# A change to a kernel

A Trainium2 kernel in raw Bass. Each change is traced through the code before it is run; then its result is given, and at the end why.

## The inputs

From the reference program:

~~~python
kernel_name = 'mk_decoder_postln_d1_seqx_r4_1eff5d'
~~~

The reference program's inputs, by name, type and shape:

~~~text
x: float32 [64, 256, 256]
ctx_1024: float32 [64, 120, 256]
L0_attn_W_in: float32 [1064, 256]
L0_attn_conv_w: float32 [544, 1, 4]
L0_attn_conv_b: float32 [544]
L0_attn_dt_bias: float32 [8]
L0_attn_A_log: float32 [8]
L0_attn_D: float32 [8]
L0_attn_norm_w: float32 [512]
L0_attn_W_out: float32 [256, 512]
L0_xattn_ln_m_w: float32 [256]
L0_xattn_ln_m_b: float32 [256]
L0_xattn_ln_l_w: float32 [256]
L0_xattn_ln_l_b: float32 [256]
L0_xattn_Wq: float32 [256, 512]
L0_xattn_Wkv: float32 [256, 1024]
L0_xattn_Wout: float32 [512, 256]
L0_ffn_cn_w1: float32 [256, 256]
L0_ffn_cn_b1: float32 [256]
L0_ffn_cn_w2: float32 [256, 128]
L0_ffn_cn_b2: float32 [128]
L0_ffn_cn_w3: float32 [128, 64]
L0_ffn_cn_b3: float32 [64]
L0_ffn_cn_w4: float32 [64, 1]
L0_ffn_cn_b4: float32 [1]
L0_ffn_gc_w1: float32 [256, 128]
L0_ffn_gc_b1: float32 [128]
L0_ffn_gc_w2: float32 [128, 64]
L0_ffn_gc_b2: float32 [64]
L0_ffn_gc_w3: float32 [64, 1]
L0_ffn_gc_b3: float32 [1]
L0_ffn_adaptive_range: float32 [1]
~~~

## The kernel

This version passes the check below. Parts that the changes do not touch are left out, as marked.

~~~python
from functools import partial
class Token:
    def __init__(self, sem, value):
        self.sem, self.value = sem, value
class Lane:
    def __init__(self, program, stage, engine, sem):
        self.program, self.stage, self.engine, self.sem, self.count = program, stage, engine, sem, 0
    def __call__(self, build, *args, after=(), signal=True, by=1, sem=None, ns=None, table=None, **kw):
        if sem is None and signal:
            self.count += by
            done = Token(self.sem, self.count)
        else:
            done = sem
        self.program.append((self.stage, self.engine, [t for t in after if t], partial(build, *args, **kw),
                             done, by, ns or duration(self.engine, args, kw), table))
        return done
class Stage:
    def __init__(self, program, name, sems):
        self.pe, self.act, self.dve, self.pool, self.sp = (
            Lane(program, name, e, s) for e, s in zip(("pe", "act", "dve", "pool", "sp"), sems))
def duration(engine, args, kw):
    shapes = [tuple(a.shape) for a in list(args) + list(kw.values()) if hasattr(a, "shape")]
# ... lines 23 to 42 left out
    def __init__(self, ap):
        self.ap, self.freed = ap, []
class Ring:
    def __init__(self, banks):
        self.banks, self.n = banks, 0
    def next(self):
        self.n += 1
        return self.banks[(self.n - 1) % len(self.banks)]
def order(program):
    HOP, SWITCH = 100, 1300
# ... lines 53 to 64 left out
    def when(t):
        for value, time in reached.get(id(t.sem), ()):
            if value >= t.value:
                return time
        return None
# ... lines 70 to 94 left out
        stage, engine, after, build, done, by, ns, table = program[i]
# ... lines 96 to 121 left out
ROW_B, ROW_DT, ROW_C, TAIL = 0, 32, 64, 80
def decoder_layer(nc, x, xT, ctx_in, par_in, w_in, w_out, wq, wkv, wo, cw1, cw2, cw3, cw4, gw1, gw2, gw3, out):
# ... lines 124 to 126 left out
    ALU, ACT, AX = mybir.AluOpType, mybir.ActivationFunctionType, mybir.AxisListType
    NSEQ, L, D = x.shape
    J = ctx_in.shape[1]
    P = 128
    KT = D // P
    TT = L // P
    H, HD, NS = 8, 64, 16
    DI = H * HD
    CT = DI // P
    NK = J + L
    JT = [(0, J)] + [(J + P * t, P) for t in range(TT)]
    TRI = L + P
    EPS = 1e-5
# ... lines 140 to 142 left out
    with es:
        def sb(name, shape, dt=F32):
            return es.enter_context(nc.sbuf_tensor(name, shape, dt))
        def sem(name):
            return es.enter_context(nc.semaphore(name))
        par = sb("par", [P, NPAR])
        def prm(name, i=0, rows=slice(0, P)):
            a = cols[name][0] + i
            return par[rows, a:a + 1]
        WIN = 2 * DI + TAIL
        w_in_hi, w_in_lo = sb("w_in_hi", [P, KT, WIN], F32R), sb("w_in_lo", [P, KT, WIN], F32R)
        wq_hi, wq_lo = sb("wq_hi", [P, KT, DI], F32R), sb("wq_lo", [P, KT, DI], F32R)
        wkv_hi, wkv_lo = sb("wkv_hi", [P, KT, 2 * DI], F32R), sb("wkv_lo", [P, KT, 2 * DI], F32R)
        w_out_sb, wo_sb = sb("w_out_sb", [P, CT, D]), sb("wo_sb", [P, CT, D])
        cw1_sb, cw2_sb = sb("cw1_sb", [P, KT, D]), sb("cw2_sb", [P, KT, P])
        cw3_sb, cw4_sb = sb("cw3_sb", [P, HD]), sb("cw4_sb", [P, 1])
        cw4_row = sb("cw4_row", [P, P])
        gw1_sb, gw2_sb = sb("gw1_sb", [P, KT, P]), sb("gw2_sb", [P, HD])
        gw3_sb, gw3_row = sb("gw3_sb", [P, 1]), sb("gw3_row", [P, P])
        ident, ones = sb("ident", [P, P]), sb("ones", [P, L])
# ... lines 163 to 165 left out
        minus_half = sb("minus_half", [P, TT])
        half_b4, half_g3 = sb("half_b4", [P, 1]), sb("half_g3", [P, 1])
        sign = sb("sign", [P, 1])
        tf_gain, gf_gain, c_base = sb("tf_gain", [P, 1]), sb("gf_gain", [P, 1]), sb("c_base", [P, 1])
        xT_sb, x_sb = sb("xT_sb", [P, 2, KT, L]), sb("x_sb", [P, 2, TT, D])
        ctx_sb = sb("ctx_sb", [P, 2, D])
        out_sb = sb("out_sb", [P, 2, TT, D])
        x_hi, x_lo = sb("x_hi", [P, KT, L], F32R), sb("x_lo", [P, KT, L], F32R)
        u, th = sb("u", [P, CT + 1, L]), sb("th", [P, CT + 1, L])
        xc, gate = sb("xc", [P, CT, L]), sb("gate", [P, CT, L])
        Bz, Cz = sb("Bz", [P, L]), sb("Cz", [P, L])
        dt_a, dt_e = sb("dt_a", [P, L]), sb("dt_e", [P, L])
# ... lines 178 to 181 left out
        G = sb("G", [P, TRI])
        Lm = sb("Lm", [P, H, TRI])
        xdt = sb("xdt", [P, TT, DI])
        g = sb("g", [P, CT, L])
        yD, sq = u[:, 0:CT, :], th[:, 0:CT, :]
        ms, rms = sb("ms", [P, TT]), sb("rms", [P, TT])
        x1_pre, x1 = sb("x1_pre", [P, TT, D]), sb("x1", [P, 2, TT, D])
        ctx_n, x1_n = sb("ctx_n", [P, D]), sb("x1_n", [P, TT, D])
        kv, kv_hi, kv_lo = sb("kv", [P, KT, NK]), sb("kv_hi", [P, KT, NK], F32R), sb("kv_lo", [P, KT, NK], F32R)
        qT = sb("qT", [P, CT, L])
        kz = sb("kz", [P, H, NK])
        V = sb("V", [P, len(JT), DI])
        NP = 4
        prob, psum_row, prow_inv = sb("prob", [P, NP, NK]), sb("psum_row", [P, NP]), sb("prow_inv", [P, NP])
        nmax = sb("nmax", [P, NP])
        probT = sb("probT", [P, NP, len(JT), L])
        oT = sb("oT", [P, CT, L])
        x2 = sb("x2", [P, TT, D])
        x2T = sb("x2T", [P, 2, KT, L])
        x2sum = sb("x2sum", [P, 2, KT])
        f_cur = sb("f_cur", [P, 2, KT, L])
        h1, h2, h3 = sb("h1", [P, KT, L]), sb("h2", [P, L]), sb("h3", [P, L])
        t4, cpl, tw = sb("t4", [P, L]), sb("cpl", [P, L]), sb("tw", [P, KT, L])
        g1, g2, tg = sb("g1", [P, 1]), sb("g2", [P, 1]), sb("tg", [P, 1])
        f_sum = tw
# ... lines 207 to 210 left out
                    sb(f"rs_{n}", [P, TT])) for n in ("mix", "ctx", "lat", "att", "ffn")}
        banks = [Bank(es.enter_context(nc.psum_tensor(f"bank{i}", [P, 512], F32))) for i in range(8)]
        ring_a, ring_b, ring_c = Ring(banks[0:2]), Ring(banks[2:5]), Ring(banks[5:8])
        program = []
        def stage(name):
            return Stage(program, name, [sem(f"{name}_{e}") for e in ("pe", "act", "dve", "pool", "sp")])
        S = stage("setup")
        M, MS, MD, MY = stage("mixer"), stage("mixer_silu"), stage("mixer_decay"), stage("mixer_y")
        X, XS, XN, XT, XV = (stage("attn"), stage("attn_scores"), stage("attn_norm"), stage("attn_turn"),
                             stage("attn_values"))
        F, LD, ST = stage("ffn"), stage("load"), stage("store")
        s_par, s_w = sem("s_par"), sem("s_w")
        s_x, s_ctx, s_out = ([sem(f"{n}{i}") for i in range(2)] for n in ("s_x", "s_ctx", "s_out"))
        mm, tr = nc.tensor.matmul, nc.tensor.transpose
        act = nc.scalar.activation
        ts, tt, stt, cp = (nc.vector.tensor_scalar, nc.vector.tensor_tensor,
                           nc.vector.scalar_tensor_tensor, nc.vector.tensor_copy)
        pts, ptt = nc.gpsimd.tensor_scalar, nc.gpsimd.tensor_tensor
        T = {}
        def tok(name, s):
            return T.get((name, s))
        loaded = [0]
        def load_w(dst, src):
            loaded[0] += 16
            return LD.sp(nc.sync.dma_start, dst, src, sem=Token(s_w, loaded[0]), by=16)
# ... lines 236 to 242 left out
        def load_ctx(s):
            i, k = s % 2, s // 2 + 1
            T["ctx_in", s] = LD.sp(nc.sync.dma_start, ctx_sb[0:J, i, :], ctx_in[s], by=16, sem=Token(s_ctx[i], 16 * k),
                                   after=[tok("ctx_used", s - 2)])
        load_w(w_raw[:, :, :], w_in.rearrange("(k p) n -> p k n", p=P))
        load_seq(0)
        for dst, src in ((wq_raw[:, :, :], wq.rearrange("(k p) n -> p k n", p=P)),
                         (wkv_raw[:, :, :], wkv.rearrange("(k p) n -> p k n", p=P)),
                         (w_out_sb[:, :, :], w_out.rearrange("(k p) n -> p k n", p=P)),
                         (wo_sb[:, :, :], wo.rearrange("(k p) n -> p k n", p=P)),
                         (cw1_sb[:, :, :], cw1.rearrange("(k p) n -> p k n", p=P)),
                         (cw2_sb[:, :, :], cw2.rearrange("(k p) n -> p k n", p=P)),
# ... lines 255 to 264 left out
        for c0 in (0, L):
# ... lines 266 to 303 left out
        def norm_stats(st, name, src, rows, ntile, after):
            stats, mv, ve, rs = stat[name]
            for i in range(ntile):
                t = st.dve(nc.vector.bn_stats, stats[0:rows, i, :], src[i], after=after)
            for i in range(ntile):
                t = st.dve(nc.vector.bn_aggr, mv[0:rows, i, :], stats[0:rows, i, :], after=[t])
            t = st.pool(pts, ve[0:rows, 0:ntile], mv[0:rows, 0:ntile, 1], EPS, None, ALU.add, after=[t])
            t = st.pool(ptt, rs[0:rows, 0:ntile], ve[0:rows, 0:ntile], minus_half[0:rows, 0:ntile], ALU.pow, after=[t])
            return t, [mv[0:rows, i, 0:1] for i in range(ntile)], [rs[0:rows, i:i + 1] for i in range(ntile)]
        def product3(st, dst, w_hi, w_lo, x_hi_, x_lo_, after, x_is_rhs=True):
            n = 0
            for k in range(KT):
                for w_, x_ in ((w_hi[k], x_hi_[k]), (w_lo[k], x_hi_[k]), (w_hi[k], x_lo_[k])):
                    a, b = (w_, x_) if x_is_rhs else (x_, w_)
                    n += 1
                    t = st.pe(mm, dst, a, b, start=n == 1, stop=n == 3 * KT, signal=n == 3 * KT,
                              after=after if n == 1 else ())
            return t
        def project(dst, c0, n, after):
            return product3(M, dst, [w_in_hi[:, k, c0:c0 + n] for k in range(KT)],
                            [w_in_lo[:, k, c0:c0 + n] for k in range(KT)],
                            [x_hi[:, k, :] for k in range(KT)], [x_lo[:, k, :] for k in range(KT)], after)
        def conv(s, src, c, rows, ready_):
            return M.act(act, u[0:rows, c, :], src, ACT.Identity, scale=prm("conv_w", 4 * c + 3, slice(0, rows)),
                         bias=prm("conv_b", c, slice(0, rows)), after=[ready_, tok("conv", s - 1), tok("g", s - 1)])
        def taps(src, c, rows, after):
            for d in (1, 2, 3):
                after = [M.dve(stt, u[0:rows, c, d:L], src[:, 0:L - d], prm("conv_w", 4 * c + 3 - d, slice(0, rows)),
                               u[0:rows, c, d:L], ALU.mult, ALU.add, after=after)]
            return after[0]
        def mixer_head(s):
            i = s % 2
            hi_ok = M.act(act, x_hi[:, :, :], xT_sb[:, i, :, :], ACT.Copy,
                          after=[tok("x_in", s), tok("in_proj", s - 1)])
            lo_ok = M.dve(tt, x_lo[:, :, :], xT_sb[:, i, :, :], x_hi[:, :, :].bitcast(F32), ALU.subtract, after=[hi_ok])
            T["xT_used", s] = lo_ok
            T["x_split", s] = [hi_ok, lo_ok]
            b = ring_c.next()
            p_ok = project(b.ap[0:TAIL, 0:L], 2 * DI, TAIL, b.freed + T["setup"] + [hi_ok, lo_ok])
            c_ok = conv(s, b.ap[0:TAIL, 0:L], CT, TAIL, p_ok)
            u_ok = taps(b.ap[0:TAIL, 0:L], CT, TAIL, [c_ok])
            a_ok = M.dve(ts, dt_a[ROW_DT:ROW_DT + H, :], b.ap[ROW_DT:ROW_DT + H, 0:L],
                         prm("dt_bias", 0, slice(ROW_DT, ROW_DT + H)), None, ALU.add,
                         after=[p_ok, tok("dt", s - 1)])
            T["dt_a", s] = a_ok
            b.freed = [a_ok]
            t_ok = MS.act(act, th[0:TAIL, CT, :], u[0:TAIL, CT, :], ACT.Tanh, after=[u_ok, tok("BC", s - 1)])
            MS.dve(stt, Bz[0:NS, :], th[0:NS, CT, :], 1.0, u[0:NS, CT, :], ALU.add, ALU.mult,
                  after=[t_ok, tok("CB", s - 1)])
            T["BC", s] = MS.dve(stt, Cz[0:NS, :], th[ROW_C:ROW_C + NS, CT, :], 1.0, u[ROW_C:ROW_C + NS, CT, :],
                               ALU.add, ALU.mult)
        def mixer_front(s):
            for j in range(CT // 2):
                b = ring_a.next()
                aps = [b.ap[:, 0:L], b.ap[:, L:2 * L]]
                after = b.freed + T["x_split", s]
                for e in range(2):
                    p_ok = project(aps[e], (2 * j + e) * P, P, after)
                    after = []
                c_ok = [conv(s, aps[e], 2 * j + e, P, p_ok) for e in range(2)]
                u_ok = [taps(aps[e], 2 * j + e, P, c_ok) for e in range(2)]
                b.freed = [u_ok[1]]
                t_ok = MS.act(act, th[:, 2 * j:2 * j + 2, :], u[:, 2 * j:2 * j + 2, :], ACT.Tanh, after=u_ok + [tok("ms", s - 1)])
                T["xc", s] = MS.dve(stt, xc[:, 2 * j:2 * j + 2, :], th[:, 2 * j:2 * j + 2, :], 1.0,
                                   u[:, 2 * j:2 * j + 2, :], ALU.add, ALU.mult, after=[t_ok, tok("xc_used", s - 1)])
            T["conv", s] = T["xc", s]
        def mixer_softplus(s):
            r = slice(ROW_DT, ROW_DT + H)
            n_ok = M.dve(stt, dt_e[r, :], dt_a[r, :], -1.0, dt_a[r, :], ALU.mult, ALU.min, after=[T["dt_a", s]])
            e_ok = M.act(act, dt_e[r, :], dt_e[r, :], ACT.Exp, table="exp", after=[n_ok])
            l_ok = M.act(act, dt_e[r, :], dt_e[r, :], ACT.Ln, table="ln", bias=ones[r, 0:1], after=[e_ok])
            T["ln", s] = l_ok
        def mixer_cum(s):
            r = slice(ROW_DT, ROW_DT + H)
            d_ok = M.dve(stt, dc[r, :], dt_a[r, :], 0.0, dt_e[r, :], ALU.max, ALU.add,
                         after=[T["ln", s], tok("dc_used", s - 1)])
            T["dt", s] = d_ok
            a_ok = M.dve(ts, dt_e[r, :], dc[r, :], a_neg[r, :], None, ALU.mult, after=[d_ok])
            c_ok = M.dve(nc.vector.tensor_tensor_scan, dc[0:H, :], ones[r, :], dt_e[r, :], 0.0, ALU.mult, ALU.add,
                         after=[a_ok])
            t = M.pool(pts, c_parts[0:H, :], dc[0:H, :], 1.0, None, ALU.mult, after=[c_ok, tok("parts_used", s - 1)])
            t = M.pool(ptt, c_rest[0:H, :], dc[0:H, :], c_parts[0:H, :], ALU.subtract, after=[t])
            t = M.pool(pts, c_mid[0:H, :], c_rest[0:H, :], 1.0, None, ALU.mult, after=[t])
            M.dve(cp, c_parts[32:32 + H, :], c_rest[0:H, :], after=[t])
            T["parts", s] = M.dve(tt, c_parts[64:64 + H, :], c_rest[0:H, :], c_mid[0:H, :], ALU.subtract)
            T["cum", s] = c_ok
        def mixer_back(s):
            for j in range(CT // 2):
                b = ring_c.next()
                after = b.freed
                for e in range(2):
                    p_ok = project(b.ap[:, e * L:(e + 1) * L], DI + (2 * j + e) * P, P, after)
                    after = []
                flat = b.ap[:, :].rearrange("p (e t) -> p e t", e=2)
                t_ok = MS.act(act, th[:, 2 * j:2 * j + 2, :], flat, ACT.Tanh, after=[p_ok, T["xc", s]])
                g_ok = MS.dve(stt, gate[:, 2 * j:2 * j + 2, :], th[:, 2 * j:2 * j + 2, :], 1.0, flat, ALU.add, ALU.mult,
                             after=[t_ok, tok("gate_used", s - 1)])
                b.freed = [g_ok]
            T["gate", s] = g_ok
            T["in_proj", s] = p_ok
            b = ring_c.next()
            for i in range(TT):
                t = M.pe(tr, b.ap[:, i * 64:i * 64 + 40], dc[0:40, i * P:(i + 1) * P], ident[0:40, 0:40],
# ... lines 407 to 443 left out
            def y_pair(q, lm_ok):
# ... lines 445 to 452 left out
                y_ok = MY.dve(stt, yD[:, q, :], xc[:, q, :], prm("D", q), b.ap[:, 0:L], ALU.mult, ALU.add,
                             after=[t])
                b.freed = [y_ok]
                T["xc_used", s] = y_ok
                g_ok = MY.pool(ptt, g[:, q, :], yD[:, q, :], gate[:, q, :], ALU.mult,
                              after=[y_ok, tok("gate", s), tok("out_proj", s - 1)])
                T["gate_used", s] = T["g", s] = g_ok
                return g_ok, MY.act(act, sq[:, q, :], g[:, q, :], ACT.Square, after=[g_ok, tok("gate", s)])
            lm_ok = {}
            for q in range(CT + 2):
# ... lines 463 to 490 left out
            n_t, mean, rstd = norm_stats(M, "mix", [x1_pre[:, i, :] for i in range(TT)], P, TT, [t])
            for i in range(TT):
                t = M.dve(ts, x1[:, s % 2, i, :], x1_pre[:, i, :], mean[i], rstd[i], ALU.subtract, ALU.mult,
                          after=[n_t, tok("x1_used", s - 2)])
            T["x1", s] = t
            n_t, mean, rstd = norm_stats(M, "lat", [x1[:, s % 2, i, :] for i in range(TT)], P, TT, [T["x1", s]])
            for i in range(TT):
                t = M.dve(ts, x1_n[:, i, :], x1[:, s % 2, i, :], mean[i], rstd[i], ALU.subtract, ALU.mult,
                          after=[n_t, tok("x1T", s - 1)])
            T["x1_n", s] = t
        def attn_context(s):
            i2 = s % 2
            n_t, mean, rstd = norm_stats(X, "ctx", [ctx_sb[0:J, i2, :]], J, 1, [tok("ctx_in", s)])
            t = X.dve(ts, ctx_n[0:J, :], ctx_sb[0:J, i2, :], mean[0], rstd[0], ALU.subtract, ALU.mult,
                      after=[n_t, tok("ctxT", s - 1)])
            T["ctx_used", s] = t
            b = ring_b.next()
            for k in range(KT):
                c_ok = X.pe(tr, b.ap[:, k * J:(k + 1) * J], ctx_n[0:J, k * P:(k + 1) * P], ident[0:J, 0:J],
                            after=b.freed + [t] + T["setup"])
            T["ctxT", s] = c_ok
            for k in range(KT):
                kv_c = X.act(act, kv[:, k, 0:J], b.ap[:, k * J:(k + 1) * J], ACT.Identity, scale=prm("ln_m_w", k),
                             bias=prm("ln_m_b", k), after=[c_ok, tok("kv_used", s - 1)])
            b.freed = [kv_c]
            T["kv_c", s] = kv_c
# ... lines 517 to 570 left out
        def attn_back(s):
            NU, LAG = H * TT, 3
# ... lines 573 to 617 left out
            for n in range(NU + LAG + 2):
# ... lines 619 to 622 left out
                if n - LAG - 1 >= 0 and (n - LAG - 1) % 4 == 3:
                    o_ok = values((n - LAG - 1) // 4)
            b = ring_b.next()
            for i in range(TT):
                for c in range(CT):
                    t = XV.pe(mm, b.ap[:, i * D:(i + 1) * D], oT[:, c, i * P:(i + 1) * P], wo_sb[:, c, :], start=c == 0,
                             stop=c == CT - 1, signal=c == CT - 1, after=b.freed + [o_ok] if i == 0 and c == 0 else ())
            T["wo", s] = t
            t = XV.dve(tt, x2[:, :, :], b.ap[:, :].rearrange("p (i d) -> p i d", i=TT), x1[:, s % 2, :, :], ALU.add,
                      after=[t, tok("x2T_pe", s - 1)])
            b.freed = [t]
            T["x1_used", s] = t
            T["x2_pre", s] = t
        def ffn(s):
            i2 = s % 2
            n_t, mean, rstd = norm_stats(F, "att", [x2[:, i, :] for i in range(TT)], P, TT, [T["x2_pre", s]])
            for i in range(TT):
                t = F.dve(ts, x2[:, i, :], x2[:, i, :], mean[i], rstd[i], ALU.subtract, ALU.mult,
                          after=[n_t, tok("x2T_pe", s - 1)])
            b = ring_c.next()
            for k in range(KT):
                for i in range(TT):
                    t_ok = F.pe(tr, b.ap[:, k * L + i * P:k * L + (i + 1) * P], x2[:, i, k * P:(k + 1) * P], ident[:, :],
                                after=b.freed + [t])
            T["x2T_pe", s] = t_ok
            for k in range(KT):
                t = F.act(act, x2T[:, s % 2, k, :], b.ap[:, k * L:(k + 1) * L], ACT.Copy,
                          accum_out=x2sum[:, s % 2, k:k + 1], after=[t_ok, tok("x2T_used", s - 2)])
            b.freed = [t]
            T["x2T", s] = t
            ready_ = T["x2T", s]
            def glob():
                b = ring_c.next()
                for k in range(KT):
                    t = F.pe(mm, b.ap[:, 0:1], gw1_sb[:, k, :], x2sum[:, i2, k:k + 1], start=k == 0, stop=k == KT - 1,
                             signal=k == KT - 1, after=b.freed + [ready_])
                t = F.act(act, g1[:, :], b.ap[:, 0:1], ACT.Gelu, table="gelu", bias=prm("gc_b1"), scale=1.0 / L,
                          after=[t, tok("g1_used", s - 1)])
                b.freed = [t]
                yield
                b = ring_c.next()
                t = F.pe(mm, b.ap[0:HD, 0:1], gw2_sb[:, :], g1[:, :], start=True, stop=True, after=b.freed + [t])
                T["g1_used", s] = t
                t = F.act(act, g2[0:HD, :], b.ap[0:HD, 0:1], ACT.Gelu, table="gelu", bias=prm("gc_b2", 0, slice(0, HD)),
                          after=[t, tok("g2_used", s - 1)])
                b.freed = [t]
                yield
                b = ring_c.next()
                t = F.pe(mm, b.ap[:, 0:1], gw3_row[:, :], g2[:, :], start=True, stop=True, after=b.freed + [t])
                T["g2_used", s] = t
                t = F.act(act, tg[:, :], b.ap[:, 0:1], ACT.Tanh, bias=half_g3[:, :], scale=0.5, after=[t, tok("base", s - 1)])
                b.freed = [t]
                T["base", s] = F.dve(stt, c_cyc[:, :], tg[:, :], gf_gain[:, :], c_base[:, :], ALU.mult, ALU.add,
                                     after=[t, tok("cycles", s - 1)])
            gen = glob()
            cur = x2T[:, i2, :, :]
            for cyc in range(3):
                b = ring_c.next()
                for m in range(KT):
                    for k in range(KT):
                        t = F.pe(mm, b.ap[:, m * L:(m + 1) * L], cw1_sb[:, k, m * P:(m + 1) * P], cur[:, k, :],
                                 start=k == 0, stop=k == KT - 1, signal=k == KT - 1,
                                 after=b.freed + [ready_] if m == 0 and k == 0 else ())
                for m in range(KT):
                    a = F.act(act, h1[:, m, :], b.ap[:, m * L:(m + 1) * L], ACT.Gelu, table="gelu", bias=prm("cn_b1", m), after=[t])
                b.freed = [a]
                if cyc == 0:
                    next(gen)
                b = ring_c.next()
                for k in range(KT):
                    t = F.pe(mm, b.ap[:, 0:L], cw2_sb[:, k, :], h1[:, k, :], start=k == 0, stop=k == KT - 1,
                             signal=k == KT - 1, after=b.freed + [a] if k == 0 else ())
                a = F.act(act, h2[:, :], b.ap[:, 0:L], ACT.Gelu, table="gelu", bias=prm("cn_b2"), after=[t])
                b.freed = [a]
                if cyc == 0:
                    next(gen)
                b = ring_c.next()
                t = F.pe(mm, b.ap[0:HD, 0:L], cw3_sb[:, :], h2[:, :], start=True, stop=True, after=b.freed + [a])
                a = F.act(act, h3[0:HD, :], b.ap[0:HD, 0:L], ACT.Gelu, table="gelu", bias=prm("cn_b3", 0, slice(0, HD)), after=[t])
                b.freed = [a]
                for _ in gen if cyc == 0 else ():
                    pass
                b = ring_c.next()
                t = F.pe(mm, b.ap[:, 0:L], cw4_row[:, :], h3[:, :], start=True, stop=True, after=b.freed + [a])
                a = F.act(act, t4[:, :], b.ap[:, 0:L], ACT.Tanh, bias=half_b4[:, :], scale=0.5, after=[t])
                b.freed = [a]
                c_ok = F.dve(ts, cpl[:, :], t4[:, :], tf_gain[:, :], c_cyc[:, :], ALU.mult, ALU.add, after=[a, T["base", s]])
                w_ok = F.dve(tt, tw[:, :, :], cur, cpl[:, :].unsqueeze(1).broadcast_to([P, KT, L]), ALU.mult, after=[c_ok])
                nxt = f_cur[:, cyc % 2, :, :]
                F.dve(tt, nxt[:, 0, :], cur[:, 0, :], tw[:, 1, :], ALU.add, after=[w_ok, tok("fsum", s - 1)])
                ready_ = F.dve(tt, nxt[:, 1, :], cur[:, 1, :], tw[:, 0, :], ALU.subtract)
                cur = nxt
            T["cycles", s] = c_ok
            f_ok = F.dve(tt, f_sum[:, :, :], cur, x2T[:, i2, :, :], ALU.add, after=[ready_, tok("fsumT", s - 1)])
            T["fsum", s] = T["x2T_used", s] = f_ok
            b = ring_c.next()
            for i in range(TT):
                for k in range(KT):
                    t = F.pe(tr, b.ap[:, i * D + k * P:i * D + (k + 1) * P], f_sum[:, k, i * P:(i + 1) * P], ident[:, :],
                             after=b.freed + [f_ok])
            T["fsumT", s] = t
            n_t, mean, rstd = norm_stats(F, "ffn", [b.ap[:, i * D:(i + 1) * D] for i in range(TT)], P, TT, [t])
            stored = Token(s_out[i2], 16 * (s // 2)) if s >= 2 else None
            for i in range(TT):
                t = F.dve(ts, out_sb[:, i2, i, :], b.ap[:, i * D:(i + 1) * D], mean[i], rstd[i], ALU.subtract, ALU.mult,
                          after=[n_t, stored])
            b.freed = [t]
            ST.sp(nc.sync.dma_start, out[s].rearrange("(i p) d -> p i d", p=P), out_sb[:, i2, :, :], by=16,
                  sem=Token(s_out[i2], 16 * (s // 2 + 1)), after=[t])
        c_cyc = sb("c_cyc", [P, 1])
        mixer_head(0)
        mixer_softplus(0)
        for p in range(NSEQ + 2):
# ... lines 736 to 746 left out
            if 1 <= p <= NSEQ:
                attn_back(p - 1)
            if p < NSEQ:
                attn_context(p)
                mixer_back(p)
            if p + 1 < NSEQ:
                mixer_head(p + 1)
                mixer_softplus(p + 1)
        queues = order(program)
        def play(name, engine):
            passed = {}
            for _, _, after, build, done, by, _, _ in queues[name]:
# ... lines 759 to 766 left out
                if done is not None:
                    ins.then_inc(done.sem, by)
        block = es.enter_context(nc.Block())
        @block.tensor
        def _(e):
            play("pe", e)
        @block.scalar
        def _(e):
            play("act", e)
        @block.vector
        def _(e):
            play("dve", e)
        @block.gpsimd
        def _(e):
            play("pool", e)
        @block.sync
        def _(e):
            play("sp", e)
            for i in range(2):
                n = (NSEQ + 1 - i) // 2
                if n:
                    e.wait_ge(s_out[i], 16 * n)
def kernel(**inputs):
    import numpy as np
# ... lines 791 to 794 left out
    P, DI, NS, H, HD = 128, 512, 16, 8, 64
# ... lines 796 to 837 left out
    dram = [nc.dram_tensor(f"in_{k}", v.shape, mybir.dt.float32, kind="ExternalInput").ap() for k, v in arrays.items()]
    result = nc.dram_tensor("result", x.shape, mybir.dt.float32, kind="ExternalOutput").ap()
# ... lines 840 to 843 left out
~~~

## The check

Each version is built for the chip and then run in the instruction-level simulator with its race detector on. The run must end, and the outputs must be finite and agree with the reference within bounds. A version can fail by a data race, a semaphore race, a deadlock, NaN or inf, wrong values, a read of memory that it has not written, or a refusal by the build. The simulator fills memory that was never written with NaN and refuses most reads of bytes that still belong to an earlier tile.

## Change 1, to the kernel above

~~~diff
--- before.py
+++ after.py
@@ -1,4 +1,5 @@
 from functools import partial
+from itertools import zip_longest
 class Token:
     def __init__(self, sem, value):
         self.sem, self.value = sem, value
@@ -183,7 +184,7 @@
         Lm = sb("Lm", [P, H, TRI])
         xdt = sb("xdt", [P, TT, DI])
         g = sb("g", [P, CT, L])
-        yD, sq = u[:, 0:CT, :], th[:, 0:CT, :]
+        yD, sq = xc, gate
         ms, rms = sb("ms", [P, TT]), sb("rms", [P, TT])
         x1_pre, x1 = sb("x1_pre", [P, TT, D]), sb("x1", [P, 2, TT, D])
         ctx_n, x1_n = sb("ctx_n", [P, D]), sb("x1_n", [P, TT, D])
@@ -197,9 +198,9 @@
         probT = sb("probT", [P, NP, len(JT), L])
         oT = sb("oT", [P, CT, L])
         x2 = sb("x2", [P, TT, D])
-        x2T = sb("x2T", [P, 2, KT, L])
-        x2sum = sb("x2sum", [P, 2, KT])
-        f_cur = sb("f_cur", [P, 2, KT, L])
+        x2T = sb("x2T", [P, KT, L])
+        x2sum = sb("x2sum", [P, KT, TT])
+        f_cur = sb("f_cur", [P, KT, L])
         h1, h2, h3 = sb("h1", [P, KT, L]), sb("h2", [P, L]), sb("h3", [P, L])
         t4, cpl, tw = sb("t4", [P, L]), sb("cpl", [P, L]), sb("tw", [P, KT, L])
         g1, g2, tg = sb("g1", [P, 1]), sb("g2", [P, 1]), sb("tg", [P, 1])
@@ -215,10 +216,11 @@
         def stage(name):
             return Stage(program, name, [sem(f"{name}_{e}") for e in ("pe", "act", "dve", "pool", "sp")])
         S = stage("setup")
-        M, MS, MD, MY = stage("mixer"), stage("mixer_silu"), stage("mixer_decay"), stage("mixer_y")
+        I, M, MS, MD, MY = stage("mixer_in"), stage("mixer"), stage("mixer_silu"), stage("mixer_decay"), stage("mixer_y")
         X, XS, XN, XT, XV = (stage("attn"), stage("attn_scores"), stage("attn_norm"), stage("attn_turn"),
                              stage("attn_values"))
-        F, LD, ST = stage("ffn"), stage("load"), stage("store")
+        F = [stage(f"ffn{i}") for i in range(TT)]
+        LD, ST = stage("load"), stage("store")
         s_par, s_w = sem("s_par"), sem("s_w")
         s_x, s_ctx, s_out = ([sem(f"{n}{i}") for i in range(2)] for n in ("s_x", "s_ctx", "s_out"))
         mm, tr = nc.tensor.matmul, nc.tensor.transpose
@@ -301,15 +303,17 @@
         w_ready = dv(ts, gw3_row[0:HD, :], ones[0:HD, 0:P], gw3_sb[0:HD, :], None, ALU.mult)
         ready = [w_ready] + consts
         T["setup"] = ready
-        def norm_stats(st, name, src, rows, ntile, after):
+        def norm_stats(st, name, src, rows, after, first=0):
             stats, mv, ve, rs = stat[name]
-            for i in range(ntile):
-                t = st.dve(nc.vector.bn_stats, stats[0:rows, i, :], src[i], after=after)
-            for i in range(ntile):
+            tiles = range(first, first + len(src))
+            c = slice(first, first + len(src))
+            for i, a in zip(tiles, src):
+                t = st.dve(nc.vector.bn_stats, stats[0:rows, i, :], a, after=after)
+            for i in tiles:
                 t = st.dve(nc.vector.bn_aggr, mv[0:rows, i, :], stats[0:rows, i, :], after=[t])
-            t = st.pool(pts, ve[0:rows, 0:ntile], mv[0:rows, 0:ntile, 1], EPS, None, ALU.add, after=[t])
-            t = st.pool(ptt, rs[0:rows, 0:ntile], ve[0:rows, 0:ntile], minus_half[0:rows, 0:ntile], ALU.pow, after=[t])
-            return t, [mv[0:rows, i, 0:1] for i in range(ntile)], [rs[0:rows, i:i + 1] for i in range(ntile)]
+            t = st.pool(pts, ve[0:rows, c], mv[0:rows, c, 1], EPS, None, ALU.add, after=[t])
+            t = st.pool(ptt, rs[0:rows, c], ve[0:rows, c], minus_half[0:rows, c], ALU.pow, after=[t])
+            return t, [mv[0:rows, i, 0:1] for i in tiles], [rs[0:rows, i:i + 1] for i in tiles]
         def product3(st, dst, w_hi, w_lo, x_hi_, x_lo_, after, x_is_rhs=True):
             n = 0
             for k in range(KT):
@@ -320,29 +324,29 @@
                               after=after if n == 1 else ())
             return t
         def project(dst, c0, n, after):
-            return product3(M, dst, [w_in_hi[:, k, c0:c0 + n] for k in range(KT)],
+            return product3(I, dst, [w_in_hi[:, k, c0:c0 + n] for k in range(KT)],
                             [w_in_lo[:, k, c0:c0 + n] for k in range(KT)],
                             [x_hi[:, k, :] for k in range(KT)], [x_lo[:, k, :] for k in range(KT)], after)
         def conv(s, src, c, rows, ready_):
-            return M.act(act, u[0:rows, c, :], src, ACT.Identity, scale=prm("conv_w", 4 * c + 3, slice(0, rows)),
-                         bias=prm("conv_b", c, slice(0, rows)), after=[ready_, tok("conv", s - 1), tok("g", s - 1)])
+            return I.act(act, u[0:rows, c, :], src, ACT.Identity, scale=prm("conv_w", 4 * c + 3, slice(0, rows)),
+                         bias=prm("conv_b", c, slice(0, rows)), after=[ready_, tok("conv", s - 1)])
         def taps(src, c, rows, after):
             for d in (1, 2, 3):
-                after = [M.dve(stt, u[0:rows, c, d:L], src[:, 0:L - d], prm("conv_w", 4 * c + 3 - d, slice(0, rows)),
+                after = [I.dve(stt, u[0:rows, c, d:L], src[:, 0:L - d], prm("conv_w", 4 * c + 3 - d, slice(0, rows)),
                                u[0:rows, c, d:L], ALU.mult, ALU.add, after=after)]
             return after[0]
         def mixer_head(s):
             i = s % 2
-            hi_ok = M.act(act, x_hi[:, :, :], xT_sb[:, i, :, :], ACT.Copy,
+            hi_ok = I.act(act, x_hi[:, :, :], xT_sb[:, i, :, :], ACT.Copy,
                           after=[tok("x_in", s), tok("in_proj", s - 1)])
-            lo_ok = M.dve(tt, x_lo[:, :, :], xT_sb[:, i, :, :], x_hi[:, :, :].bitcast(F32), ALU.subtract, after=[hi_ok])
+            lo_ok = I.dve(tt, x_lo[:, :, :], xT_sb[:, i, :, :], x_hi[:, :, :].bitcast(F32), ALU.subtract, after=[hi_ok])
             T["xT_used", s] = lo_ok
             T["x_split", s] = [hi_ok, lo_ok]
             b = ring_c.next()
             p_ok = project(b.ap[0:TAIL, 0:L], 2 * DI, TAIL, b.freed + T["setup"] + [hi_ok, lo_ok])
             c_ok = conv(s, b.ap[0:TAIL, 0:L], CT, TAIL, p_ok)
             u_ok = taps(b.ap[0:TAIL, 0:L], CT, TAIL, [c_ok])
-            a_ok = M.dve(ts, dt_a[ROW_DT:ROW_DT + H, :], b.ap[ROW_DT:ROW_DT + H, 0:L],
+            a_ok = I.dve(ts, dt_a[ROW_DT:ROW_DT + H, :], b.ap[ROW_DT:ROW_DT + H, 0:L],
                          prm("dt_bias", 0, slice(ROW_DT, ROW_DT + H)), None, ALU.add,
                          after=[p_ok, tok("dt", s - 1)])
             T["dt_a", s] = a_ok
@@ -354,7 +358,7 @@
                                ALU.add, ALU.mult)
         def mixer_front(s):
             for j in range(CT // 2):
-                b = ring_a.next()
+                b = ring_c.next()
                 aps = [b.ap[:, 0:L], b.ap[:, L:2 * L]]
                 after = b.freed + T["x_split", s]
                 for e in range(2):
@@ -363,10 +367,23 @@
                 c_ok = [conv(s, aps[e], 2 * j + e, P, p_ok) for e in range(2)]
                 u_ok = [taps(aps[e], 2 * j + e, P, c_ok) for e in range(2)]
                 b.freed = [u_ok[1]]
-                t_ok = MS.act(act, th[:, 2 * j:2 * j + 2, :], u[:, 2 * j:2 * j + 2, :], ACT.Tanh, after=u_ok + [tok("ms", s - 1)])
+                t_ok = MS.act(act, th[:, 2 * j:2 * j + 2, :], u[:, 2 * j:2 * j + 2, :], ACT.Tanh, after=u_ok + [tok("gate", s - 1)])
                 T["xc", s] = MS.dve(stt, xc[:, 2 * j:2 * j + 2, :], th[:, 2 * j:2 * j + 2, :], 1.0,
                                    u[:, 2 * j:2 * j + 2, :], ALU.add, ALU.mult, after=[t_ok, tok("xc_used", s - 1)])
             T["conv", s] = T["xc", s]
+            for j in range(CT // 2):
+                b = ring_c.next()
+                after = b.freed
+                for e in range(2):
+                    p_ok = project(b.ap[:, e * L:(e + 1) * L], DI + (2 * j + e) * P, P, after)
+                    after = []
+                flat = b.ap[:, :].rearrange("p (e t) -> p e t", e=2)
+                t_ok = MS.act(act, th[:, 2 * j:2 * j + 2, :], flat, ACT.Tanh, after=[p_ok, T["xc", s]])
+                g_ok = MS.dve(stt, gate[:, 2 * j:2 * j + 2, :], th[:, 2 * j:2 * j + 2, :], 1.0, flat, ALU.add, ALU.mult,
+                             after=[t_ok, tok("ms", s - 1)])
+                b.freed = [g_ok]
+            T["gate", s] = g_ok
+            T["in_proj", s] = p_ok
         def mixer_softplus(s):
             r = slice(ROW_DT, ROW_DT + H)
             n_ok = M.dve(stt, dt_e[r, :], dt_a[r, :], -1.0, dt_a[r, :], ALU.mult, ALU.min, after=[T["dt_a", s]])
@@ -388,19 +405,6 @@
             T["parts", s] = M.dve(tt, c_parts[64:64 + H, :], c_rest[0:H, :], c_mid[0:H, :], ALU.subtract)
             T["cum", s] = c_ok
         def mixer_back(s):
-            for j in range(CT // 2):
-                b = ring_c.next()
-                after = b.freed
-                for e in range(2):
-                    p_ok = project(b.ap[:, e * L:(e + 1) * L], DI + (2 * j + e) * P, P, after)
-                    after = []
-                flat = b.ap[:, :].rearrange("p (e t) -> p e t", e=2)
-                t_ok = MS.act(act, th[:, 2 * j:2 * j + 2, :], flat, ACT.Tanh, after=[p_ok, T["xc", s]])
-                g_ok = MS.dve(stt, gate[:, 2 * j:2 * j + 2, :], th[:, 2 * j:2 * j + 2, :], 1.0, flat, ALU.add, ALU.mult,
-                             after=[t_ok, tok("gate_used", s - 1)])
-                b.freed = [g_ok]
-            T["gate", s] = g_ok
-            T["in_proj", s] = p_ok
             b = ring_c.next()
             for i in range(TT):
                 t = M.pe(tr, b.ap[:, i * 64:i * 64 + 40], dc[0:40, i * P:(i + 1) * P], ident[0:40, 0:40],
@@ -453,10 +457,9 @@
                 y_ok = MY.dve(stt, yD[:, q, :], xc[:, q, :], prm("D", q), b.ap[:, 0:L], ALU.mult, ALU.add,
                              after=[t])
                 b.freed = [y_ok]
-                T["xc_used", s] = y_ok
                 g_ok = MY.pool(ptt, g[:, q, :], yD[:, q, :], gate[:, q, :], ALU.mult,
                               after=[y_ok, tok("gate", s), tok("out_proj", s - 1)])
-                T["gate_used", s] = T["g", s] = g_ok
+                T["xc_used", s] = g_ok
                 return g_ok, MY.act(act, sq[:, q, :], g[:, q, :], ACT.Square, after=[g_ok, tok("gate", s)])
             lm_ok = {}
             for q in range(CT + 2):
@@ -488,19 +491,19 @@
                           ALU.mult, ALU.add, after=[r_ok, o_ok])
             b2.freed = [t]
             T["x_used", s] = t
-            n_t, mean, rstd = norm_stats(M, "mix", [x1_pre[:, i, :] for i in range(TT)], P, TT, [t])
+            n_t, mean, rstd = norm_stats(M, "mix", [x1_pre[:, i, :] for i in range(TT)], P, [t])
             for i in range(TT):
                 t = M.dve(ts, x1[:, s % 2, i, :], x1_pre[:, i, :], mean[i], rstd[i], ALU.subtract, ALU.mult,
                           after=[n_t, tok("x1_used", s - 2)])
             T["x1", s] = t
-            n_t, mean, rstd = norm_stats(M, "lat", [x1[:, s % 2, i, :] for i in range(TT)], P, TT, [T["x1", s]])
+            n_t, mean, rstd = norm_stats(M, "lat", [x1[:, s % 2, i, :] for i in range(TT)], P, [T["x1", s]])
             for i in range(TT):
                 t = M.dve(ts, x1_n[:, i, :], x1[:, s % 2, i, :], mean[i], rstd[i], ALU.subtract, ALU.mult,
                           after=[n_t, tok("x1T", s - 1)])
             T["x1_n", s] = t
         def attn_context(s):
             i2 = s % 2
-            n_t, mean, rstd = norm_stats(X, "ctx", [ctx_sb[0:J, i2, :]], J, 1, [tok("ctx_in", s)])
+            n_t, mean, rstd = norm_stats(X, "ctx", [ctx_sb[0:J, i2, :]], J, [tok("ctx_in", s)])
             t = X.dve(ts, ctx_n[0:J, :], ctx_sb[0:J, i2, :], mean[0], rstd[0], ALU.subtract, ALU.mult,
                       after=[n_t, tok("ctxT", s - 1)])
             T["ctx_used", s] = t
@@ -627,108 +630,116 @@
                 for c in range(CT):
                     t = XV.pe(mm, b.ap[:, i * D:(i + 1) * D], oT[:, c, i * P:(i + 1) * P], wo_sb[:, c, :], start=c == 0,
                              stop=c == CT - 1, signal=c == CT - 1, after=b.freed + [o_ok] if i == 0 and c == 0 else ())
+                T["x2_pre", s, i] = XV.dve(tt, x2[:, i, :], b.ap[:, i * D:(i + 1) * D], x1[:, s % 2, i, :], ALU.add,
+                                           after=[t, T.get(("x2T_pe", s - 1, i))])
             T["wo", s] = t
-            t = XV.dve(tt, x2[:, :, :], b.ap[:, :].rearrange("p (i d) -> p i d", i=TT), x1[:, s % 2, :, :], ALU.add,
-                      after=[t, tok("x2T_pe", s - 1)])
-            b.freed = [t]
-            T["x1_used", s] = t
-            T["x2_pre", s] = t
+            b.freed = [T["x2_pre", s, TT - 1]]
+            T["x1_used", s] = T["x2_pre", s, TT - 1]
         def ffn(s):
             i2 = s % 2
-            n_t, mean, rstd = norm_stats(F, "att", [x2[:, i, :] for i in range(TT)], P, TT, [T["x2_pre", s]])
-            for i in range(TT):
-                t = F.dve(ts, x2[:, i, :], x2[:, i, :], mean[i], rstd[i], ALU.subtract, ALU.mult,
-                          after=[n_t, tok("x2T_pe", s - 1)])
-            b = ring_c.next()
-            for k in range(KT):
-                for i in range(TT):
-                    t_ok = F.pe(tr, b.ap[:, k * L + i * P:k * L + (i + 1) * P], x2[:, i, k * P:(k + 1) * P], ident[:, :],
-                                after=b.freed + [t])
-            T["x2T_pe", s] = t_ok
-            for k in range(KT):
-                t = F.act(act, x2T[:, s % 2, k, :], b.ap[:, k * L:(k + 1) * L], ACT.Copy,
-                          accum_out=x2sum[:, s % 2, k:k + 1], after=[t_ok, tok("x2T_used", s - 2)])
-            b.freed = [t]
-            T["x2T", s] = t
-            ready_ = T["x2T", s]
+            x2T_ok, base = {}, {}
             def glob():
-                b = ring_c.next()
+                st, b = F[TT - 1], banks[TT - 1]
                 for k in range(KT):
-                    t = F.pe(mm, b.ap[:, 0:1], gw1_sb[:, k, :], x2sum[:, i2, k:k + 1], start=k == 0, stop=k == KT - 1,
-                             signal=k == KT - 1, after=b.freed + [ready_])
-                t = F.act(act, g1[:, :], b.ap[:, 0:1], ACT.Gelu, table="gelu", bias=prm("gc_b1"), scale=1.0 / L,
-                          after=[t, tok("g1_used", s - 1)])
+                    for i in range(TT):
+                        t = st.pe(mm, b.ap[:, 0:1], gw1_sb[:, k, :], x2sum[:, k, i:i + 1], start=k + i == 0,
+                                  stop=k + i == KT + TT - 2, signal=k + i == KT + TT - 2,
+                                  after=b.freed + [x2T_ok[n] for n in range(TT)])
+                T["x2sum_used", s] = t
+                t = st.act(act, g1[:, :], b.ap[:, 0:1], ACT.Gelu, table="gelu", bias=prm("gc_b1"), scale=1.0 / L,
+                           after=[t, tok("g1_used", s - 1)])
                 b.freed = [t]
                 yield
-                b = ring_c.next()
-                t = F.pe(mm, b.ap[0:HD, 0:1], gw2_sb[:, :], g1[:, :], start=True, stop=True, after=b.freed + [t])
+                t = st.pe(mm, b.ap[0:HD, 0:1], gw2_sb[:, :], g1[:, :], start=True, stop=True, after=b.freed + [t])
                 T["g1_used", s] = t
-                t = F.act(act, g2[0:HD, :], b.ap[0:HD, 0:1], ACT.Gelu, table="gelu", bias=prm("gc_b2", 0, slice(0, HD)),
-                          after=[t, tok("g2_used", s - 1)])
+                t = st.act(act, g2[0:HD, :], b.ap[0:HD, 0:1], ACT.Gelu, table="gelu", bias=prm("gc_b2", 0, slice(0, HD)),
+                           after=[t, tok("g2_used", s - 1)])
                 b.freed = [t]
                 yield
-                b = ring_c.next()
-                t = F.pe(mm, b.ap[:, 0:1], gw3_row[:, :], g2[:, :], start=True, stop=True, after=b.freed + [t])
+                t = st.pe(mm, b.ap[:, 0:1], gw3_row[:, :], g2[:, :], start=True, stop=True, after=b.freed + [t])
                 T["g2_used", s] = t
-                t = F.act(act, tg[:, :], b.ap[:, 0:1], ACT.Tanh, bias=half_g3[:, :], scale=0.5, after=[t, tok("base", s - 1)])
+                t = st.act(act, tg[:, :], b.ap[:, 0:1], ACT.Tanh, bias=half_g3[:, :], scale=0.5, after=[t, tok("base", s - 1)])
                 b.freed = [t]
-                T["base", s] = F.dve(stt, c_cyc[:, :], tg[:, :], gf_gain[:, :], c_base[:, :], ALU.mult, ALU.add,
-                                     after=[t, tok("cycles", s - 1)])
-            gen = glob()
-            cur = x2T[:, i2, :, :]
-            for cyc in range(3):
-                b = ring_c.next()
-                for m in range(KT):
+                T["base", s] = st.dve(stt, c_cyc[:, :], tg[:, :], gf_gain[:, :], c_base[:, :], ALU.mult, ALU.add,
+                                      after=[t] + [T.get(("cycles", s - 1, n)) for n in range(TT)])
+                yield
+            def chain(i, gen):
+                st, b = F[i], banks[i]
+                cols_ = slice(i * P, (i + 1) * P)
+                n_t, mean, rstd = norm_stats(st, "att", [x2[:, i, :]], P, [T["x2_pre", s, i]], first=i)
+                t = st.dve(ts, x2[:, i, :], x2[:, i, :], mean[0], rstd[0], ALU.subtract, ALU.mult, after=[n_t])
+                yield
+                for k in range(KT):
+                    t_ok = st.pe(tr, b.ap[:, k * P:(k + 1) * P], x2[:, i, k * P:(k + 1) * P], ident[:, :],
+                                 after=b.freed + [t])
+                T["x2T_pe", s, i] = t_ok
+                for k in range(KT):
+                    t = st.act(act, x2T[:, k, cols_], b.ap[:, k * P:(k + 1) * P], ACT.Copy,
+                               accum_out=x2sum[:, k, i:i + 1],
+                               after=[t_ok, T.get(("fsum", s - 1, i)), tok("x2sum_used", s - 1)])
+                b.freed = [t]
+                x2T_ok[i] = ready_ = t
+                yield
+                cur, nxt = x2T[:, :, cols_], f_cur[:, :, cols_]
+                for cyc in range(3):
+                    for m in range(KT):
+                        for k in range(KT):
+                            t = st.pe(mm, b.ap[:, m * P:(m + 1) * P], cw1_sb[:, k, m * P:(m + 1) * P], cur[:, k, :],
+                                      start=k == 0, stop=k == KT - 1, signal=k == KT - 1,
+                                      after=b.freed + [ready_] if m == 0 and k == 0 else ())
+                    for m in range(KT):
+                        a = st.act(act, h1[:, m, cols_], b.ap[:, m * P:(m + 1) * P], ACT.Gelu, table="gelu",
+                                   bias=prm("cn_b1", m), after=[t])
+                    b.freed = [a]
+                    yield
+                    for _ in zip(gen, (0,)) if cyc == 0 else ():
+                        pass
                     for k in range(KT):
-                        t = F.pe(mm, b.ap[:, m * L:(m + 1) * L], cw1_sb[:, k, m * P:(m + 1) * P], cur[:, k, :],
-                                 start=k == 0, stop=k == KT - 1, signal=k == KT - 1,
-                                 after=b.freed + [ready_] if m == 0 and k == 0 else ())
-                for m in range(KT):
-                    a = F.act(act, h1[:, m, :], b.ap[:, m * L:(m + 1) * L], ACT.Gelu, table="gelu", bias=prm("cn_b1", m), after=[t])
-                b.freed = [a]
-                if cyc == 0:
-                    next(gen)
-                b = ring_c.next()
+                        t = st.pe(mm, b.ap[:, 0:P], cw2_sb[:, k, :], h1[:, k, cols_], start=k == 0, stop=k == KT - 1,
+                                  signal=k == KT - 1, after=b.freed + [a] if k == 0 else ())
+                    a = st.act(act, h2[:, cols_], b.ap[:, 0:P], ACT.Gelu, table="gelu", bias=prm("cn_b2"), after=[t])
+                    b.freed = [a]
+                    yield
+                    for _ in zip(gen, (0,)) if cyc == 0 else ():
+                        pass
+                    t = st.pe(mm, b.ap[0:HD, 0:P], cw3_sb[:, :], h2[:, cols_], start=True, stop=True, after=b.freed + [a])
+                    a = st.act(act, h3[0:HD, cols_], b.ap[0:HD, 0:P], ACT.Gelu, table="gelu",
+                               bias=prm("cn_b3", 0, slice(0, HD)), after=[t])
+                    b.freed = [a]
+                    yield
+                    for _ in gen if cyc == 0 else ():
+                        pass
+                    t = st.pe(mm, b.ap[:, 0:P], cw4_row[:, :], h3[:, cols_], start=True, stop=True, after=b.freed + [a])
+                    a = st.act(act, t4[:, cols_], b.ap[:, 0:P], ACT.Tanh, bias=half_b4[:, :], scale=0.5, after=[t])
+                    b.freed = [a]
+                    yield
+                    c_ok = st.dve(ts, cpl[:, cols_], t4[:, cols_], tf_gain[:, :], c_cyc[:, :], ALU.mult, ALU.add,
+                                  after=[a, T["base", s]])
+                    w_ok = st.dve(tt, tw[:, :, cols_], cur, cpl[:, cols_].unsqueeze(1).broadcast_to([P, KT, P]), ALU.mult,
+                                  after=[c_ok, T.get(("fsumT", s - 1, i))])
+                    st.dve(tt, nxt[:, 0, :], cur[:, 0, :], tw[:, 1, cols_], ALU.add, after=[w_ok])
+                    ready_ = st.dve(tt, nxt[:, 1, :], cur[:, 1, :], tw[:, 0, cols_], ALU.subtract)
+                    cur = nxt
+                    yield
+                T["cycles", s, i] = c_ok
+                f_ok = st.dve(tt, f_sum[:, :, cols_], cur, x2T[:, :, cols_], ALU.add, after=[ready_])
+                T["fsum", s, i] = f_ok
+                yield
                 for k in range(KT):
-                    t = F.pe(mm, b.ap[:, 0:L], cw2_sb[:, k, :], h1[:, k, :], start=k == 0, stop=k == KT - 1,
-                             signal=k == KT - 1, after=b.freed + [a] if k == 0 else ())
-                a = F.act(act, h2[:, :], b.ap[:, 0:L], ACT.Gelu, table="gelu", bias=prm("cn_b2"), after=[t])
-                b.freed = [a]
-                if cyc == 0:
-                    next(gen)
-                b = ring_c.next()
-                t = F.pe(mm, b.ap[0:HD, 0:L], cw3_sb[:, :], h2[:, :], start=True, stop=True, after=b.freed + [a])
-                a = F.act(act, h3[0:HD, :], b.ap[0:HD, 0:L], ACT.Gelu, table="gelu", bias=prm("cn_b3", 0, slice(0, HD)), after=[t])
-                b.freed = [a]
-                for _ in gen if cyc == 0 else ():
-                    pass
-                b = ring_c.next()
-                t = F.pe(mm, b.ap[:, 0:L], cw4_row[:, :], h3[:, :], start=True, stop=True, after=b.freed + [a])
-                a = F.act(act, t4[:, :], b.ap[:, 0:L], ACT.Tanh, bias=half_b4[:, :], scale=0.5, after=[t])
-                b.freed = [a]
-                c_ok = F.dve(ts, cpl[:, :], t4[:, :], tf_gain[:, :], c_cyc[:, :], ALU.mult, ALU.add, after=[a, T["base", s]])
-                w_ok = F.dve(tt, tw[:, :, :], cur, cpl[:, :].unsqueeze(1).broadcast_to([P, KT, L]), ALU.mult, after=[c_ok])
-                nxt = f_cur[:, cyc % 2, :, :]
-                F.dve(tt, nxt[:, 0, :], cur[:, 0, :], tw[:, 1, :], ALU.add, after=[w_ok, tok("fsum", s - 1)])
-                ready_ = F.dve(tt, nxt[:, 1, :], cur[:, 1, :], tw[:, 0, :], ALU.subtract)
-                cur = nxt
-            T["cycles", s] = c_ok
-            f_ok = F.dve(tt, f_sum[:, :, :], cur, x2T[:, i2, :, :], ALU.add, after=[ready_, tok("fsumT", s - 1)])
-            T["fsum", s] = T["x2T_used", s] = f_ok
-            b = ring_c.next()
-            for i in range(TT):
-                for k in range(KT):
-                    t = F.pe(tr, b.ap[:, i * D + k * P:i * D + (k + 1) * P], f_sum[:, k, i * P:(i + 1) * P], ident[:, :],
-                             after=b.freed + [f_ok])
-            T["fsumT", s] = t
-            n_t, mean, rstd = norm_stats(F, "ffn", [b.ap[:, i * D:(i + 1) * D] for i in range(TT)], P, TT, [t])
-            stored = Token(s_out[i2], 16 * (s // 2)) if s >= 2 else None
-            for i in range(TT):
-                t = F.dve(ts, out_sb[:, i2, i, :], b.ap[:, i * D:(i + 1) * D], mean[i], rstd[i], ALU.subtract, ALU.mult,
-                          after=[n_t, stored])
-            b.freed = [t]
+                    t = st.pe(tr, b.ap[:, k * P:(k + 1) * P], f_sum[:, k, cols_], ident[:, :], after=b.freed + [f_ok])
+                T["fsumT", s, i] = t
+                n_t, mean, rstd = norm_stats(st, "ffn", [b.ap[:, 0:D]], P, [t], first=i)
+                stored = Token(s_out[i2], 16 * (s // 2)) if s >= 2 else None
+                t = st.dve(ts, out_sb[:, i2, i, :], b.ap[:, 0:D], mean[0], rstd[0], ALU.subtract, ALU.mult,
+                           after=[n_t, stored])
+                b.freed = [t]
+                T["out", s, i] = t
+                yield
+            gens = [chain(i, glob() if i == TT - 1 else iter(())) for i in range(TT)]
+            for step in zip_longest(*gens[::-1]):
+                pass
             ST.sp(nc.sync.dma_start, out[s].rearrange("(i p) d -> p i d", p=P), out_sb[:, i2, :, :], by=16,
-                  sem=Token(s_out[i2], 16 * (s // 2 + 1)), after=[t])
+                  sem=Token(s_out[i2], 16 * (s // 2 + 1)), after=[T["out", s, i] for i in range(TT)])
         c_cyc = sb("c_cyc", [P, 1])
         mixer_head(0)
         mixer_softplus(0)
@@ -744,11 +755,12 @@
             if p < NSEQ:
                 mixer_front(p)
                 mixer_cum(p)
+            if p < NSEQ:
+                mixer_back(p)
             if 1 <= p <= NSEQ:
                 attn_back(p - 1)
             if p < NSEQ:
                 attn_context(p)
-                mixer_back(p)
             if p + 1 < NSEQ:
                 mixer_head(p + 1)
                 mixer_softplus(p + 1)
~~~

### Trace

1. The hunks, in diff order.
 - `zip_longest` is imported.
 - `yD, sq` become aliases of `xc` and `gate` instead of slices of `u` and `th`.
 - `x2T` and `f_cur` lose their leading 2; `x2sum` becomes `[P, KT, TT]`.
 - Stage `I` takes the input projection, conv and taps; `F` becomes one stage per row tile.
 - `norm_stats` takes `first`, and works on columns `first..`.
 - `mixer_front` moves from `ring_a` to `ring_c`, and takes over the gate projection from `mixer_back`.
 - `y_pair` drops the tokens `g` and `gate_used`; `xc_used` becomes `g_ok`.
 - `attn_back` adds the residual per row tile, inside the `wo` loop.
 - `ffn` becomes two interleaved chains on `banks[0]` and `banks[1]`.
 - `mixer_back(p)` now precedes `attn_back(p - 1)`.

2. Sizes. `b.ap[:, i * D:(i + 1) * D]` for two tiles fills 512 columns in the passing code, and `b.ap[:, L:2 * L]` does too, so D = 256, L = 256, KT = 2, TT = 2 and CT = 4. One bank holds 512 fp32 columns. The SBUF total shrinks (`x2T` and `f_cur` halve).

3. Aliases. Does writing `yD` into `xc` destroy something still needed? `y_ok` reads and writes `xc[:, q, :]` elementwise in one instruction. The lines that build `xdt` from `xc` are left out, so that reader cannot be traced fully; `y_ok` does wait for the y matmul. The pool multiply waits for `y_ok`, and the next sequence's `xc` write waits for `tok("xc_used", s - 1)`, now the last `g_ok`. `sq` overwrites `gate[:, q, :]` after `g_ok`, the last reader of that gate; the next gate write waits for `tok("ms", s - 1)`. Closed on the printed lines.

4. `u` and `th`. Without `tok("g", s - 1)`, conv waits for `tok("conv", s - 1)`, the last `xc` product on the MS vector lane, which is later in that lane than the `Bz`/`Cz` reads of the tail chunk. `yD` no longer lives in `u`, so nothing else reads it. `th` is last read by the gate product, and `tok("gate", s - 1)` orders the new tanh after it.

5. Stage `I` against `M`. `dt_a` is produced on `I.dve` and read by `M.dve` with `after=[T["dt_a", s]]`; its overwrite waits for `tok("dt", s - 1)`. `x_hi` waits for `tok("in_proj", s - 1)`, set in `mixer_front(s - 1)`, which is emitted before `mixer_head(s)`. These cross-stage orders have tokens.

6. Generators. Is `T["base", s]` set before it is read? `zip(gen, (0,))` calls `next(gen)` twice: once for the pair, once more before the tuple runs out. So at step 4 chain 1 emits both the gw1 and the gw2 part; at step 5 it emits gw3 and `base`. Chains read `base` at step 7. `x2T_ok` for both tiles is filled at step 2, before step 4. No KeyError and no lost piece.

7. `banks[1]` shared by `glob` and chain 1. The cw1 gelu sets `b.freed = [a]`; gw1 waits for it, its gelu sets `freed`, gw2 waits, then gw3, then cw2 waits for the tanh through `b.freed + [a]`. In gw1, start is at k + i = 0 and stop at k + i = 2, four matmuls into one column: (0,0), (0,1), (1,0), (1,1). Both sums are included, and the scale is still 1/L. `ring_a` has no other printed user; a user in the left-out lines would share the same `Bank.freed`.

8. Single `f_cur`. In cycle 1 `cur` and `nxt` are the same bytes. `tw` is complete before either half is rewritten (`after=[w_ok]`), each half reads only itself plus `tw`, and the cw1 matmuls that read `cur` finished before the tanh that `c_ok` awaits. Across sequences, `w_ok` waits for `fsumT` of s - 1, which follows `f_ok`. Values agree with the two-buffer form.

9. `x2T`, `x2sum`, `h1`, `t4`, `c_cyc`. `x2T` waits for `("fsum", s - 1, i)`; `x2sum` also for `x2sum_used`; `base` waits for both `cycles` tokens. `h1` of a cycle is rewritten after cw1 of that cycle, which is behind the previous cw2 on PE; the Trainium skill's TensorE page states that matmuls complete in program order. `t4` is rewritten after a chain through `ready_`. These close.

10. Statistics columns. `first=i` selects separate columns of `stats`, `mv`, `ve` and `rs`, and each chain's pool step waits for its own aggregate, so the two `F` stages share no bytes there.

11. The `wo` loop. Before, one add waited for the last `t`, after all 8 matmuls of both tiles. Now, for i = 0, four matmuls write columns 0..255 of the `ring_b` bank, the fourth signals, and `XV.dve(tt, x2[:, i, :], b.ap[:, i * D:(i + 1) * D], ...)` waits for that `t`. The i = 1 matmuls carry `after=... if i == 0 and c == 0 else ()`, hence no wait. Can PE be writing columns 256..511 while the vector engine reads columns 0..255? Both lie in the same 2 KiB bank on all 128 partitions. For the read side there is, of this bank's matmuls, only the PE count of tile 0; for the write side nothing. Nothing orders the two.

12. Does disjointness of columns rescue it? The Trainium skill's PSUM page says a TensorE write and a VectorE read in one bank and quadrant collide even at disjoint columns, with wrong read data. Elsewhere in the printed code each reader waits for the last write to its bank: conv uses the `p_ok` of e = 1 even for `aps[0]`, and the cw1 gelu waits for the last m. A second vector read, for i = 1, comes after the last matmul and is clean. `b.freed` takes that second add, so the next ring user is safe; only the first add is exposed.

13. Could the left-out `order` or `play` add a wait? Nothing printed passes a dependency from the first add to the i = 1 matmuls, so no token exists for it. PE has four matmuls ready while the first add starts.

14. Weighing. The aliases, generators, single buffers and semaphores close on printed lines. The remaining fault is the unordered PE write and vector read of one PSUM bank in `attn_back`, present for every sequence. The forecast is a PSUM bank conflict, reported as a race; the remaining doubt is whether the detector counts disjoint columns.

Verdict before the run: it fails with a data race (chance of passing: 33 in 100).

### Result

The version failed with a data race.

~~~text
PsumBankConflict: PSUM bank conflict (core 0): DVE READ(bank3) and the earlier PE WRITE(bank3) both use PSUM bank 3, partitions 0-31, and nothing orders them: the earlier instruction is PE instruction #408 and engine DVE is only synchronized with PE instructions through #404.
Prior Instruction I-574 :  PE Matmult out=[dt.float32@bank3_set+256:[[512, 128], [1, 256]]] in=[dt.float32@wo_sb_set+768:[[1024, 128], [1, 256]], dt.float32@oT_set+896:[[1024, 128], [1, 128]]] start_tensor_calc=False stop_tensor_calc=True tile_size=(128, 128) tile_position=(0, 0)  update:S[attn_values_pe]++1
Current Instruction I-42116 : DVE TensorTensor wait:S[attn_values_pe]>=5 out=[dt.float32@x2_set:[[512, 128], [1, 256]]] in=[dt.float32@bank3_set:[[512, 128], [1, 256]], dt.float32@x1_set:[[1024, 128], [1, 256]]] op=AluOpType.add  update:S[attn_values_dve]++1
~~~

## Trying a fix

Step 11 found it. DVE synchronized through PE #404, tile 0's fourth matmul (`attn_values_pe` >= 5), reads bank3 while PE #408, tile 1's last, writes it at +256. Both adds must wait for tile 1's last `t`; separate adds keep the per-tile tokens.

~~~diff
--- before.py
+++ after.py
@@ -631,4 +631,5 @@
                     t = XV.pe(mm, b.ap[:, i * D:(i + 1) * D], oT[:, c, i * P:(i + 1) * P], wo_sb[:, c, :], start=c == 0,
                              stop=c == CT - 1, signal=c == CT - 1, after=b.freed + [o_ok] if i == 0 and c == 0 else ())
+            for i in range(TT):
                 T["x2_pre", s, i] = XV.dve(tt, x2[:, i, :], b.ap[:, i * D:(i + 1) * D], x1[:, s % 2, i, :], ALU.add,
                                            after=[t, T.get(("x2T_pe", s - 1, i))])
~~~

With the adds in their own loop, `t` is the signalling matmul of tile 1, so no PE write to the bank remains when either add reads it. The lane counts stay the same, no memory is added, and `b.freed` still holds the second add. The remaining risk is a second fault behind the first, in the aliases, the moved `mixer_back` or the left-out users of `ring_a`; the printed lines show none. Chance of passing: 82 in 100.

The patched version passed the check.

In the patched code both adds wait for the bank's last matmul, and the pass shows that the reported conflict is gone; the patched version was not run on a chip. The patch cures the fault, keeps per-tile adds and tokens, and gives up overlapping tile 0's add with tile 1's matmuls. "Both adds must wait for tile 1's last `t`" is too strong: tile 1's first matmul waiting for tile 0's add would order them too. The other hunks passed only together.

## Why change 1 failed

The deciding rule is the PSUM page's of the Trainium skill: two engines on one bank and 32-partition quadrant need an order, disjoint columns or not. Before the change, the single add over both tiles waited for the last `t`, after all 8 matmuls. By that page an overlap raises `PSUM_COLLISION` and mostly corrupts the read, so a chip is exposed (not run).

The trace in hindsight. Step 11 decided it, with step 12 supplying the bank rule.

Step 7 is false at "then gw3, then cw2 waits for the tanh". By step 6's own count the first `zip` emits only gw1 and gw2, so cw2 waits for the gw2 gelu; gw3 is emitted after cw2, and cw3 waits for the tanh. The bank is ordered either way.

The doubt in step 14, whether disjoint columns count, is settled: the detector works by bank and partitions. Step 3 left the `xdt` reader untraced, and step 13 leaned on unseen `order` and `play`; the message confirms that no order existed. The patched version passed with the aliases and left-out lines unchanged, which shows no fault there but proves none of those hunks alone.

To carry over. When a PSUM reader is moved inside the loop that fills its bank, check that later trips' matmuls into that same bank and 32-partition quadrant are ordered against the read, even where their columns are disjoint.
